# A change to a kernel

A Trainium2 kernel in raw Bass. Each change is traced through the code before it is run; then its result is given, and at the end why.

## The inputs

From the reference program:

~~~python
kernel_name = 'mk_gps_d1_gnn_r8_33d41a'
~~~

The reference program's inputs, by name, type and shape:

~~~text
x: float32 [6250, 256]
src: int32 [100000]
dst: int32 [100000]
L0_gnn_W: float32 [256, 256]
L0_mix_wq: float32 [256, 256]
L0_mix_bq: float32 [256]
L0_mix_wk: float32 [256, 256]
L0_mix_bk: float32 [256]
L0_mix_wv: float32 [256, 256]
L0_mix_bv: float32 [256]
L0_mix_wo: float32 [256, 256]
L0_mix_bo: float32 [256]
L0_ffn_Wr: float32 [256, 8]
L0_ffn_br: float32 [8]
L0_ffn_ln_g: float32 [8, 256]
L0_ffn_ln_b: float32 [8, 256]
L0_ffn_W1: float32 [8, 256, 1024]
L0_ffn_b1: float32 [8, 1024]
L0_ffn_W2: float32 [8, 1024, 256]
L0_ffn_b2: float32 [8, 256]
~~~

## The kernel

This version passes the check below. Parts that the changes do not touch are left out, as marked.

~~~python
import concourse.bass as bass
from concourse import mybir
from contextlib import ExitStack
F32, BF16, I32, I16 = mybir.dt.float32, mybir.dt.bfloat16, mybir.dt.int32, mybir.dt.int16
ALU = mybir.AluOpType
ACT = mybir.ActivationFunctionType
AX = mybir.AxisListType
P = 128
N_NODES = 6250
D = 256
KD = D // P
NT = -(-N_NODES // P)
LAST = N_NODES - (NT - 1) * P
# ... lines 14 to 44 left out
CPAD = CG * P
E = 8
TOPK = 2
H = 1024
# ... lines 49 to 55 stand in the diff
PC = 14
assert EC % NT == 0 and SORTN % (8 * GSTEPS) == 0 and NT % 4 == 1 and ST % 2 == 1
CT_DVE = 14
HG = 4
# ... lines 60 to 63 left out
assert PICKS % PC == 0 and PC % 2 == 0 and (PICKS // PC) % 2 == 1 and ST % 4 == 1
# ... lines 65 to 67 left out
        self.eng, self.sem, self.count = eng, sem, 0
    def add(self, ins):
        self.count += 1
        return ins.then_inc(self.sem, 1)
    def sync(self):
        self.eng.wait_ge(self.sem, self.count)
    def link(self, ins):
        self.add(ins)
        self.sync()
def when(eng, tick, sem, value):
    if not isinstance(value, int):
        eng.wait_ge(sem, value)
        eng.sem_inc(tick, 1)
    elif value > 0:
        eng.wait_ge(sem, value)
def tiles(eng, body, slots=2):
    for t in range(slots):
        body(t, t)
    with eng.Fori(1, NT // slots) as i:
# ... lines 87 to 90 left out
def gps_layer(nc, x, src, dst, src_rest, dst_rest, gnn_w, wq, bq, wkv, bkv, wo, bo,
              wr, br, ln_gT, ln_bT, w1, b1, w2, b2, out):
    ctx = ExitStack()
    with ctx:
        def sb(name, words, dt=F32):
            return ctx.enter_context(nc.sbuf_tensor(name, [P, words], dt))
        def sem(name):
            return ctx.enter_context(nc.semaphore(name))
        def dram(name, shape, dt):
            return nc.dram_tensor(name, shape, dt, kind="Internal").ap()
        table = dram("table", [NT * P, D], F32)
# ... lines 102 to 108 stand in the diff
        ACC = sb("ACC", (NT + 1) * D)
        CONST = sb("CONST", 4 * P)
        SMALL = sb("SMALL", 27 * 50)
        BIG = sb("BIG", 5650)
        S1, S2 = KD * NT * P, NT * D
        def piece(area, at, n, dt=F32):
            words = n if dt in (F32, I32) else (n + 1) // 2
            ap = area[:, at:at + words]
            return ap if dt == F32 else ap.bitcast(dt)
        def grid(area, at, a, b, dt=F32):
            return piece(area, at, a * b, dt).rearrange("p (a b) -> p a b", b=b)
        ident, iota, tri, ones = (CONST[:, k * P:(k + 1) * P] for k in range(4))
        acc = grid(ACC, 0, NT + 1, D)
        def small(k, n=NT, dt=F32):
            return piece(SMALL, 50 * k, n, dt)
        rstd, nmr, mask, dinv, junk = (small(k) for k in range(5))
        gate0, gate1 = small(5), small(6)
        bqc, pcol = small(9, KD), piece(SMALL, 452, 1)
        g_s, b_s = grid(SMALL, 454, KD, E), grid(SMALL, 470, KD, E)
        col = [small(k, 50) for k in range(10, 24)]
        sdeg, dinv2, var2 = small(7), small(8), small(0)
        stat_in, stat_root = grid(SMALL, 1000, 2, 50), grid(SMALL, 1100, 2, 50)
        unscale, rstd2, nmr2 = small(1), small(25), small(26)
        q_all = grid(W1A, 0, KD, NT * P)
        xr = grid(W2A, 0, NT, D)
        oh_lo = [grid(W1A, S1 + s * 1416, P, HB, BF16) for s in range(2)]
        oh_hi = [grid(W1A, S1 + s * 1416 + HB * P // 2, NT, HB, BF16) for s in range(2)]
        digits = grid(W2A, S2 + 1400, P, HB, BF16)
        bias3 = W1A[0:3, S1 + 2832:S1 + 2832 + 3 * D // 2].bitcast(BF16)
        ones_b = W1A[0:3, S1 + 3216:S1 + 3216 + P // 2].bitcast(BF16)
        bias_in3 = ACC[0:3, 0:3 * D]
        bias_rest = ACC[0:3, 3 * D:6 * D]
        bias_parts = [ACC[0:3, 6 * D + k * 3 * D // 2:6 * D + (k + 1) * 3 * D // 2].bitcast(BF16) for k in range(3)]
        bias_pick = [ACC[0:3, 12 * D + k:12 * D + k + 1] for k in range(3)]
        wkv_s, gw_s, wq_s = grid(BIG, 0, KD, 2 * D), grid(BIG, 1024, KD, D), grid(BIG, 1536, KD, D)
        xn = [piece(BIG, 2048 + 256 * s, D) for s in range(2)]
        xnT = [grid(BIG, 2560 + 256 * s, KD, P) for s in range(2)]
        ka, kb, kc = (piece(BIG, 3072 + 256 * k, D) for k in range(3))
        vbuf = grid(BIG, 3840, KD, P + 1)
        srcI, dstI, packed = (piece(W2A, S2 + k * EC, EC, I32) for k in range(3))
        group_of, lo_of, hi_of = (piece(W2A, S2 + 3 * EC + k * EC // 2, EC, BF16) for k in range(3))
        group_cmp = grid(W2A, S2 + 1000, CG, NGR - 1)
        row_no, row_place, *row_step = (piece(W2A, S2 + 1400 + NROWS * k, NROWS) for k in range(4))
# ... lines 152 to 154 left out
        stats_x = grid(BIG, 3072, NT, 6)
        zeros = W2A[:, S2 + 3528:S2 + 3528 + D]
        work = piece(BIG, 4098, SORTN)
        workI = piece(BIG, 4098, SORTN, I32)
        sorted_g, sorted_i = piece(BIG, 4962, GV), piece(BIG, 4962, GV, I32)
        stage_raw = [piece(BIG, 5034 + GV * s, GV, I32) for s in range(2)]
        row_at = [piece(BIG, 5178 + GR * s, GR, I32) for s in range(2)]
        row_all = piece(BIG, 5214, NROWS, I32)
        NF = SORTN - EC
        fill, fill_flat, fillI = grid(BIG, 5430, NGR, ROW - 1), piece(BIG, 5430, NF), piece(BIG, 5510, NF, I32)
        chunk_g = BIG[0:CG, 5440:5440 + P]
        chunk_w = BIG[0:CG, 5568:5568 + P // UNROLL]
        chunk_wI = BIG[0:CG, 5600:5600 + P // UNROLL].bitcast(I32)
        head_mask, wo_s = piece(W1A, S1, P), grid(W1A, S1 + P, KD, D)
        NH = P // DEPTH
        kv_ext = grid(W1A, S1 + 640, KD, P + NH)
        ksum = piece(W1A, S1 + 1152, KD)
        q_neg, q_exp, q_relu = (piece(W1A, S1 + 1200 + 256 * k, D) for k in range(3))
        mixed, mixedT = piece(W1A, S1 + 1968, D), grid(W1A, S1 + 2224, KD, P)
        q_den = piece(W1A, S1 + 2480, KD * NH)
        raw, src_u, dst_u, same = (piece(BIG, 1024 * k, CPAD, I32) for k in range(4))
        raw3 = grid(BIG, 0, CG, P, I32)
        lo_f, dst_f, same_f = piece(BIG, 1024, CPAD), piece(BIG, 2048, CPAD), piece(BIG, 3072, CPAD)
        G = [grid(BIG, UNROLL * D * s, UNROLL, D) for s in range(BATCHES)]
        dst_T, lo_neg = piece(W2A, S2, CHUNKS, I32), piece(W2A, S2 + CHUNKS, CHUNKS)
        OH = [grid(area, at, UNROLL, GN) for area, at in ((BIG, 4098), (W2A, S2 + 2 * CHUNKS))]
        group_row = W2A[0:1, S2 + 2976:S2 + 2976 + CPAD // UNROLL].bitcast(I32)
        iota2 = piece(W2A, S2 + 3232, GN)
        idx_s = [piece(W2A, S2 + 3784 + UNROLL * s, UNROLL, I32) for s in range(BATCHES)]
        NE = NT * E
        R0 = KD * H * 4 + E * D
        logits, pick0, pick1, both, tmp, rank, totals, runs = (grid(W1A, R0 + NE * k, NT, E) for k in range(8))
        xs2 = [grid(BIG, 512 * s, 2, D) for s in range(4)]
        x2T = [grid(BIG, 2048 + 512 * s, 2 * KD, P) for s in range(4)]
        wr_s, br_s = grid(BIG, 5448, KD, E), piece(BIG, 5464, E)
        stats2 = grid(BIG, 5150, NT, 6)
        expert_m8 = grid(BIG, 4192, NT, E)
        exp_tot, exp_tiles, exp_base, slot_e, exp_i = (piece(BIG, 4592 + 16 * k, E) for k in range(5))
        expI = piece(BIG, 4680, E, I32)
        pc_digits = grid(BIG, 0, P, PC, BF16)
        pc_at = [grid(BIG, 896 * (1 + s), P, PC, BF16) for s in range(2)]
        pc_tile = [grid(BIG, 2688 + 736 * s, ST, PC, BF16) for s in range(2)]
# ... lines 197 to 207 stand in the diff
        b2_all = piece(W1A, KD * H * 4, E * D)
# ... lines 209 to 217 stand in the diff
        consts_ready = sem("consts_ready")
        pads_set = sem("pads_set")
        edges_in, x_in_s, weights_in = sem("edges_in"), sem("x_in"), sem("weights_in")
        cleared_edges = sem("cleared_edges")
# ... lines 222 to 245 left out
        x2T_ps, x2T_ready, logit_ps = sem("x2T_ps"), sem("x2T_ready"), sem("logit_ps")
        res_ready, pc_rows = sem("res_ready"), sem("pc_rows")
        pick_ready, gap_ready, gap_exp, ranks_ps, places_ready = (
            sem("pick_ready"), sem("gap_ready"), sem("gap_exp"), sem("ranks_ps"), sem("places_ready"))
# ... lines 250 to 261 stand in the diff
            sp.dma_start(srcI[:, 0:FULL], src).then_inc(edges_in, 16)
            sp.dma_start(dstI[:, 0:FULL], dst).then_inc(edges_in, 16)
            sp.wait_ge(pads_set, 1)
            with nc.allow_non_contiguous_dma(reason="one edge per partition"):
# ... lines 266 to 270 left out
            sp.dma_start(xr[0:LAST, NT - 1, :], x[(NT - 1) * P:N_NODES, :]).then_inc(x_in_s, 16)
            sp.dma_start(wkv_s, wkv.rearrange("(k p) n -> p k n", p=P)).then_inc(weights_in, 16)
            sp.dma_start(gw_s, gnn_w.rearrange("(k p) n -> p k n", p=P)).then_inc(weights_in, 16)
            sp.dma_start(wq_s, wq.rearrange("(k p) n -> p k n", p=P)).then_inc(weights_in, 16)
            sp.dma_start(bqc, bq).then_inc(weights_in, 16)
            sp.wait_ge(consts_ready, 1)
# ... lines 277 to 282 stand in the diff
                sp.wait_ge(table_ready, k + 1)
                ts_ = slice(k * TPART, (k + 1) * TPART)
                sp.dma_start(table.rearrange("(t p) d -> p t d", p=P)[:, ts_, :], acc[:, ts_, :]).then_inc(table_out, 16)
            sp.dma_start(wo_s, wo.rearrange("(k p) n -> p k n", p=P)).then_inc(wo_in, 16)
# ... lines 287 to 298 left out
            sp.dma_start(b2_all, b2.rearrange("e (o n) -> o (e n)", o=1).to_broadcast([P, E * D])).then_inc(b2_in, 16)
            sp.wait_ge(cleared_edges, 16)
            sp.wait_ge(added, BATCHES * STEPS * UNROLL)
            for j in range(NPAIR):
                n = min(2, NT - 2 * j)
                sp.wait_ge(xs_ready, 2 * j + n)
                sp.dma_start(token_x[2 * j * P:(2 * j + n) * P, :].rearrange("(t p) d -> p t d", p=P), xs2[j % 4][:, 0:n, :]
                             ).then_inc(xs_out[j % 4], 16)
            sp.dma_start(W2A[:, :].rearrange("p (e c n) -> p e c n", e=E, c=KH),
# ... lines 308 to 314 left out
            def expert_of(t):
                return nc.sync.value_load(expert_row[0:1, bass.ds(t, 1)], min_val=0, max_val=E - 1)
            def load_w1(t, s):
                e = expert_of(t)
                when(sp, tk_s, hid_ps, t - 3)
# ... lines 320 to 346 stand in the diff
            ch.add(pool.memset(zeros, 0.0))
            ch.sync()
            pool.sem_inc(consts_ready, 1)
            ch.add(pool.memset(ident, 0.0))
# ... lines 351 to 354 left out
            ch.add(pool.iota(pcol, pattern=[[0, 1]], base=0, channel_multiplier=1, allow_small_or_imprecise_dtypes=True))
            ch.add(pool.iota(junk, pattern=[[0, NT]], base=SLOTS, channel_multiplier=1, allow_small_or_imprecise_dtypes=True))
            ch.sync()
            ch.add(pool.affine_select(out=ident, in_=ident, compare_op=ALU.not_equal, fill=1.0, base=0,
# ... lines 359 to 361 left out
            ch.add(pool.affine_select(out=mask[:, NT - 1:NT], in_=mask[:, NT - 1:NT], compare_op=ALU.is_ge, fill=0.0,
                                      base=LAST - 1, pattern=[[0, 1]], channel_multiplier=-1))
            ch.sync()
            pool.sem_inc(consts_ready, 1)
            ch.add(pool.memset(ones_b, 1.0))
            for k in range(3):
                ch.add(pool.tensor_scalar(bias_pick[k], pcol[0:3, :], float(k), None, ALU.is_equal, ALU.bypass))
# ... lines 369 to 379 left out
            pool.sem_inc(bias3_ready, 1)
# ... lines 381 to 383 left out
            for g in range(1, NBK):
                ch.link(pool.tensor_scalar(row_step[g % 2], row_no, col[4][:, g:g + 1], col[3][:, g:g + 1], ALU.is_ge, ALU.mult))
                ch.link(pool.tensor_tensor(row_place, row_place, row_step[g % 2], ALU.add))
            ch.link(pool.tensor_copy(row_all, row_place))
            pool.sem_inc(rows_ready, 1)
            pool.wait_ge(cleared_edges, 16)
            def scatter_group(g, s):
                when(pool, tk_g, stage_ready, g + 1)
                for j in range(GR):
                    pool.indirect_dma_start(edge_rows, bass.IndirectOffsetOnAxis(ap=row_at[s][:, j:j + 1], axis=0),
                                            stage_raw[s][:, ROW * j:ROW * (j + 1)], None).then_inc(scat[s], 16)
            with pool.Fori(0, NG // 2) as i:
# ... lines 396 to 398 left out
            def gather_batch(n, h):
                when(pool, tk_g, idx_ready, n + 1)
                for u in range(UNROLL):
                    if u % 2 == 0:
                        when(pool, tk_g, seg, (n - BATCHES) * UNROLL + u + 2)
                    pool.indirect_dma_start(G[h][:, u, :], None, table,
                                            bass.IndirectOffsetOnAxis(ap=idx_s[h][:, u:u + 1], axis=0)).then_inc(gath[h][u // 2], 16)
            for h in range(BATCHES):
                gather_batch(h, h)
            with pool.Fori(1, STEPS) as i:
                for h in range(BATCHES):
# ... lines 410 to 432 stand in the diff
            def tt(o, a, b, op):
                return dve.tensor_tensor(o, a, b, op)
            def ts(o, a, s1, op0, s2=None, op1=ALU.bypass):
                return dve.tensor_scalar(o, a, s1, s2, op0, op1)
# ... lines 437 to 442 left out
            dve.sem_inc(pads_set, 1)
# ... lines 444 to 453 left out
            dve.sem_inc(group_of_ready, 1)
            ch.link(tt(packed, srcI, dstI, ALU.is_equal))
# ... lines 456 to 458 left out
            ch.link(dve.scalar_tensor_tensor(out=lo_of, in0=packed, scalar=float(2 * P), in1=dstI, op0=ALU.mult, op1=ALU.add))
            cnt, need, nrow, off_step, rs, nch, cb, off, t0 = col[0:9]
            nI = small(19, 50, I32)
            with dve.Fori(0, CT_DVE // 7) as i:
                for u in range(7):
                    t = i * 7 + u
                    dve.tensor_scalar(eq_scratch[u % 2], group_of, iota[:, bass.ds(t, 1)], None, ALU.is_equal, ALU.add,
                                      accum_out=cnt[:, bass.ds(t, 1)])
                    if u != 0:
                        dve.drain()
# ... lines 469 to 471 left out
            ch.link(ts(nI[:, 0:NGR], cnt[:, 0:NGR], float(ROW - 1), ALU.add))
            ch.link(ts(nI[:, 0:NGR], nI[:, 0:NGR], ROW.bit_length() - 1, ALU.logical_shift_right))
            ch.link(dve.tensor_copy(nrow[:, 0:NGR], nI[:, 0:NGR]))
            ch.add(dve.scalar_tensor_tensor(out=need[:, 0:NGR], in0=nrow[:, 0:NGR], scalar=float(ROW), in1=cnt[:, 0:NGR],
                                            op0=ALU.mult, op1=ALU.subtract))
            ch.link(dve.reduce_sum(t0[:, 0:1], nrow[:, 0:NGR], axis=AX.X))
            ch.link(ts(nrow[:, NGR:NBK], t0[:, 0:1], -1.0, ALU.mult, float(NROWS), ALU.add))
            dve.sem_inc(counts_ready, 1)
            for j in range(ROW - 1):
                ch.add(ts(fill[:, :, j], need[:, 0:NGR], float(j), ALU.is_gt))
            ch.add(ts(t0[:, 0:NGR], iota[:, 0:NGR], -1.0, ALU.mult, float(NGR), ALU.add))
# ... lines 483 to 485 left out
            ch.add(ts(fill_flat[:, 0:nf], fill_flat[:, 0:nf], -1.0, ALU.mult, float(NGR), ALU.add))
            ch.add(dve.memset(fill_flat[:, nf:NF], float(NGR)))
            ch.sync()
            ch.link(ts(fillI, fill_flat, float(GN * ((1 << CODE) + 1)), ALU.mult))
            ch.add(ts(workI[:, EC:SORTN], fillI, MASK, ALU.bitwise_xor, FLAG, ALU.bitwise_or))
            dve.wait_ge(prefix_ready, 1)
            nb = slice(0, NBK)
            ch.link(ts(nI[:, nb], B[6][:, 64:64 + NBK], float(RPC - 1), ALU.add))
# ... lines 494 to 499 left out
            ch.link(dve.scalar_tensor_tensor(out=off[:, nb], in0=cb[:, nb], scalar=float(RPC), in1=rs[:, nb],
# ... lines 501 to 503 left out
            dve.sem_inc(offsets_ready, 1)
# ... lines 505 to 517 left out
            def onehots(t, s):
# ... lines 519 to 522 left out
                tt(oh_hi[s], digits[:, 0:NT, :], hi, ALU.is_equal).then_inc(oh_ready, 1)
            def sort_group(g, s, first, hist):
                for u in range(GSTEPS):
                    eight = sorted_g[:, 8 * u:8 * u + 8]
                    dve.max(eight, work)
                    dve.drain()
# ... lines 529 to 531 left out
                    dve.drain()
# ... lines 533 to 536 left out
                dve.tensor_copy(row_at[s], row_all[:, bass.ds(g * GR, GR)]).then_inc(stage_ready, 1)
                dve.drain()
            dve.wait_ge(x_in_s, 32)
            with dve.Fori(0, NT // 7) as i:
                for u in range(7):
                    t = i * 7 + u
                    dve.bn_stats(stats_x[:, bass.ds(t, 1), :], xr[:, bass.ds(t, 1), :]).then_inc(bn_done, 1)
# ... lines 544 to 546 left out
            dve.sem_inc(std_in, 1)
# ... lines 548 to 550 left out
            dve.sem_inc(norm_ready, 1)
# ... lines 552 to 559 left out
            dve.sem_inc(cgroup_ready, 1)
# ... lines 561 to 576 left out
            dve.sem_inc(cgroup_row, 1)
            ch.link(ts(col[9][:, 0:NT], B[5][:, 0:NT], 1.0, ALU.add))
            dve.sem_inc(std_in, 1)
# ... lines 580 to 599 left out
            dve.sem_inc(kvbd_ready, 1)
            def divide(t):
# ... lines 602 to 606 left out
                dve.drain()
                dve.reciprocal(q_den, q_den)
                dve.drain()
                tt(mixed.rearrange("p (g h d) -> p g h d", g=KD, h=NH), res[:, :, 0:P].rearrange("p g (h d) -> p g h d", h=NH),
                   den.unsqueeze(3).to_broadcast([P, KD, NH, DEPTH]), ALU.mult).then_inc(q_mixed, 1)
            def add_attention(t):
                dve.drain()
# ... lines 614 to 617 left out
            def add_inputs(t):
                dve.drain()
# ... lines 620 to 630 left out
            dve.sem_inc(unpacked, 1)
# ... lines 632 to 637 left out
            dve.sem_inc(unp_out, 1)
# ... lines 639 to 641 left out
            def add_sums(n):
                word = groups_of(n)
                for u in range(UNROLL):
# ... lines 645 to 647 left out
                    dve.drain()
# ... lines 649 to 673 left out
            dve.drain()
            dve.wait_ge(q_added, NT)
            def statistics(g):
                for t in g:
                    dve.bn_stats(stats2[:, t:t + 1, :], acc[:, t:t + 1, :])
                dve.drain()
            def variances(g):
                part = slice(g.start, g.stop)
                st6, n = stats2[:, part, :], len(g)
                sums, dm, var = small(18)[:, part], small(19)[:, part], var2[:, part]
# ... lines 684 to 686 left out
                dve.drain()
                dve.scalar_tensor_tensor(out=dm, in0=dm, scalar=0.25, in1=dm, op0=ALU.mult, op1=ALU.mult)
                dve.drain()
                dve.scalar_tensor_tensor(out=var, in0=var, scalar=1.0 / D, in1=dm, op0=ALU.mult, op1=ALU.add)
                dve.drain()
                tt(var, var, dinv2[:, part], ALU.mult)
                dve.drain()
                ts(stat_in[:, 1, part], var, LN_EPS, ALU.add)
                ts(stat_in[:, 0, part], var, 1.0 + LN_EPS, ALU.mult, LN_EPS * LN_EPS, ALU.add)
                dve.drain()
                dve.sem_inc(std_in, 1)
            def scales(k, g):
                part = slice(g.start, g.stop)
                dve.wait_ge(std_out, k + 3)
                dve.reciprocal(rstd2[:, part], stat_root[:, 0, part])
                dve.drain()
                tt(rstd2[:, part], rstd2[:, part], dinv[:, part], ALU.mult)
                dve.drain()
                dve.scalar_tensor_tensor(out=nmr2[:, part], in0=small(18)[:, part], scalar=-0.5, in1=rstd2[:, part],
                                         op0=ALU.mult, op1=ALU.mult)
                dve.drain()
                dve.sem_inc(norm2_ready, 1)
            statistics(LGROUPS[0])
            variances(LGROUPS[0])
            for k, g in enumerate(LGROUPS):
# ... lines 712 to 719 left out
            ch.link(ts(slot_e, iota[:, 0:E], -float(E), ALU.add))
# ... lines 721 to 727 left out
            for k, (top, pick) in enumerate(((best, pick0), (second, pick1))):
                ch.link(dve.tensor_reduce(top, logits, axis=AX.X, op=ALU.max))
                ch.link(tt(tmp, logits, top.unsqueeze(2).to_broadcast(full), ALU.is_equal))
                ch.link(tt(tmp, tmp, expert_m8, ALU.mult))
                ch.link(dve.tensor_reduce(which, tmp, axis=AX.X, op=ALU.min))
                ch.link(tt(pick, expert_m8, which.unsqueeze(2).to_broadcast(full), ALU.is_equal))
# ... lines 734 to 737 left out
            dve.sem_inc(pick_ready, 1)
            ch.link(tt(second, second, best, ALU.subtract))
            dve.sem_inc(gap_ready, 1)
# ... lines 741 to 752 left out
            ch.link(ts(expI, exp_tot, float(P - 1), ALU.add))
# ... lines 754 to 757 left out
            ch.link(ts(slot_e[:, 0:E - 1], exp_i[:, 0:E - 1], pcol, ALU.is_le))
            ch.link(dve.reduce_sum(exp_tot[:, 0:1], slot_e[:, 0:E - 1], axis=AX.X))
            ch.link(dve.tensor_copy(slot_eI, exp_tot[:, 0:1]))
            dve.sem_inc(slot_e_ready, 1)
            ch.link(ts(exp_base, exp_base, float(P), ALU.mult))
# ... lines 763 to 766 left out
            for c, pick in enumerate((pick0, pick1)):
                pf = col[13][:, 0:NT]
                ch.link(tt(tmp, rank, pick, ALU.mult))
                ch.link(dve.tensor_reduce(pf, tmp, axis=AX.X, op=ALU.add))
                ch.link(tt(pf, pf, mask, ALU.mult))
                ch.link(tt(pf, pf, junk, ALU.add))
                if c:
                    ch.link(dve.scalar_tensor_tensor(out=pf, in0=inv, scalar=float(P), in1=pf, op0=ALU.mult, op1=ALU.add))
                ch.link(dve.tensor_copy(slotI[:, c * NT:(c + 1) * NT], pf))
            for s in range(4):
# ... lines 777 to 783 stand in the diff
            ch.add(ts(digitI, slotI, P - 1, ALU.bitwise_and))
            ch.add(dve.tensor_copy(pc_digits, iota.unsqueeze(2).to_broadcast([P, P, PC])))
            ch.sync()
            ch.link(dve.tensor_copy(slot_at, digitI))
            ch.link(ts(digitI, slotI, 7, ALU.logical_shift_right))
            ch.link(dve.tensor_copy(slot_tile, digitI))
            def slot_digits(g, s):
                def cols(a, rows):
                    return a[:, bass.ds(g * PC, PC)].unsqueeze(1).to_broadcast([P, rows, PC])
                when(dve, tk_v, pc_used, g - 1)
                tt(pc_at[s], pc_digits, cols(slot_at, P), ALU.is_equal)
                tt(pc_tile[s], pc_digits[:, 0:ST, :], cols(slot_tile, ST), ALU.is_equal)
                dve.drain()
                dve.sem_inc(pc_ready, 1)
                tt(pc_tokens[s][:, 0:ST, :], pc_tile[s], cols(pick_col, ST), ALU.mult)
                dve.drain()
                dve.sem_inc(pc_ready, 1)
# ... lines 801 to 827 stand in the diff
                e = expert_of(t)
                when(dve, tk_v, xsT_ps, t + 1)
                when(dve, tk_v, hid_ps, t - 1)
                for k in range(KD):
                    last = ts(x_inT[s][:, k, :], B[6][:, s * D + k * P:s * D + (k + 1) * P], g_s[:, k, bass.ds(e, 1)], ALU.mult,
                              b_s[:, k, bass.ds(e, 1)], ALU.add)
                last.then_inc(xsT_ready, 1)
# ... lines 835 to 870 stand in the diff
            def cp(o, i, fn=ACT.Copy, **kw):
                return nc.scalar.activation(o, i, fn, **kw)
            act.wait_ge(group_of_ready, 1)
            for k in range(NGR - CT_DVE + 1):
                cp(sign_scratch[k % 2], group_of, ACT.Sign, bias=sign_bias[:, k:k + 1], accum_out=signs[:, k:k + 1])
                if k:
                    act.drain()
            act.sem_inc(signs_ready, 1)
# ... lines 879 to 882 left out
            def normalize(t, s):
                when(act, tk_a, t_ready, t - 1)
                xt = xr[:, bass.ds(t, 1), :].rearrange("p o d -> p (o d)")
                cp(xn[s], xt, ACT.Identity, scale=rstd[:, bass.ds(t, 1)], bias=nmr[:, bass.ds(t, 1)]).then_inc(xn_ready, 1)
            def transposed(t, s):
                when(act, tk_a, t_ready, t + 1)
                when(act, tk_a, hq_ready, t - 1)
                cp(xnT[s], B[0][:, s * D:(s + 1) * D].rearrange("p (g n) -> p g n", g=KD)).then_inc(xnT_ready, 1)
            def keys_values(t):
                when(act, tk_a, kv_ready, t + 1)
                when(act, tk_a, kv_done, t)
                cp(ka, B[1][:, 0:D], ACT.Relu, scale=-1.0)
                cp(kc, B[1][:, 0:D], ACT.Relu)
                act.drain()
                cp(kb, ka, ACT.Exp, scale=-1.0)
                m = mask[:, bass.ds(t, 1)]
# ... lines 899 to 901 left out
                act.drain()
                act.sem_inc(kvfm_ready, 1)
            def features_queries(t):
                when(act, tk_a, hq_ready, t + 1)
                cp(acc[:, bass.ds(t, 1), :].rearrange("p o d -> p (o d)"), B[2][:, 0:D])
                for g in range(KD):
                    last = cp(q_all[:, g, bass.ds(t * P, P)], B[2][:, D + g * P:D + (g + 1) * P], ACT.Identity,
# ... lines 909 to 919 left out
            with act.Fori(1, NT // 2) as i:
# ... lines 921 to 927 left out
            def query_terms(t, part):
                qt = q_all[:, :, bass.ds(t * P, P)]
                g3 = lambda a: a.rearrange("p (g n) -> p g n", g=KD)
                if part == 0:
                    when(act, tk_a, q_ps, t)
                    cp(g3(q_neg), qt, ACT.Relu, scale=-1.0)
                elif part == 1:
                    cp(g3(q_relu), qt, ACT.Relu)
                else:
                    act.drain()
                    cp(q_exp, q_neg, ACT.Exp, scale=-1.0).then_inc(q_terms, 1)
            def transposed_mix(t):
                when(act, tk_a, q_mixedT_ps, t + 1)
                when(act, tk_a, q_out, t)
                cp(mixedT, B[4][:, 0:D].rearrange("p (g n) -> p g n", g=KD)).then_inc(q_mixedT, 1)
            def indices(n, h):
                for half in gath[h]:
                    when(act, tk_a, half, (n - h) * (32 // BATCHES))
                act.copy(idx_s[h], dst_T[:, bass.ds(n * UNROLL, UNROLL)]).then_inc(idx_ready, 1)
            def onehots(n, h):
                when(act, tk_a, seg, (n - 1) * UNROLL)
                for u in range(UNROLL):
                    cp(OH[h % 2][:, u, :], iota2, ACT.Abs, bias=lo_neg[:, bass.ds(n * UNROLL + u, 1)])
                act.drain()
# ... lines 952 to 963 left out
            with act.Fori(1, NT) as i:
                index_step(i)
            index_step(NT)
            with act.Fori(NT + 1, STEPS - 1) as i:
# ... lines 968 to 980 left out
            def roots(k):
                part = slice(LGROUPS[k].start, LGROUPS[k].stop)
                act.wait_ge(std_in, k + 3)
                cp(stat_root[:, :, part], stat_in[:, :, part], ACT.Sqrt).then_inc(std_out, 1)
            roots(0)
            for k, g in enumerate(LGROUPS):
                act.wait_ge(norm2_ready, k + 1)
                for t in g:
# ... lines 989 to 992 left out
                    cp(xs2[j % 4][:, t % 2, :], acc[:, t, :], ACT.Identity, scale=rstd2[:, t:t + 1], bias=nmr2[:, t:t + 1]
# ... lines 994 to 1001 left out
            cp(gate1, col[11][:, 0:NT], ACT.Exp).then_inc(gap_exp, 1)
            for g in range(PICKS // PC):
# ... lines 1004 to 1006 left out
                cp(pc_tokens[g % 2][:, ST:2 * ST, :], pc_tile[g % 2], scale=row_1).then_inc(pc_rows, 1)
            for t in range(NT):
                last = cp(acc[:, t, :], acc[:, t, :], scale=dinv[:, t:t + 1])
            last.then_inc(res_ready, 1)
            act.wait_ge(lnb_in, 48)
            act.wait_ge(slot_e_in, 16)
            def expert(t, s):
                e = nc.scalar.value_load(expert_row[0:1, bass.ds(t, 1)], min_val=0, max_val=E - 1)
                when(act, tk_a, hid_ps, t + 1)
                when(act, tk_a, y_ps, t - 1)
                for c in range(KH):
# ... lines 1018 to 1045 stand in the diff
            pe.wait_ge(consts_ready, 2)
            pe.wait_ge(counts_ready, 1)
            mm(B[6][:, 0:NBK], tri, col[2][:, 0:NBK], start=True, stop=True)
            mm(B[6][:, 64:64 + NBK], ones, col[2][:, 0:NBK], start=True, stop=True).then_inc(prefix_ready, 1)
            pe.wait_ge(bias3_ready, 1)
            pe.wait_ge(weights_in, 64)
            zb = zeros.bitcast(BF16)
            mm(B[3][:, 0:P + 1], zeros[:, 0:P], zeros[:, 0:P + 1], start=True, stop=False)
            mm(B[4][:, 0:P + 1], zeros[:, 0:P], zeros[:, 0:P + 1], start=True, stop=False)
            mm(B[5][:, 0:NT], zb[:, 0:P], zb[:, 0:NT], start=True, stop=False)
            def transpose_x(t, s):
                when(pe, tk_t, xn_ready, t + 1)
                when(pe, tk_t, xnT_ready, t - 1)
                for k in range(KD):
                    last = nc.tensor.transpose(B[0][:, s * D + k * P:s * D + (k + 1) * P], xn[s][:, k * P:(k + 1) * P], ident)
                last.then_inc(t_ready, 1)
            def keys_values(t, s):
                when(pe, tk_t, xnT_ready, t + 1)
                when(pe, tk_t, kvfm_ready, t)
# ... lines 1065 to 1068 left out
            def features_queries(t, s):
                when(pe, tk_t, proj_out, t)
# ... lines 1071 to 1077 left out
            def sum_kv(t):
                when(pe, tk_t, kvfm_ready, t + 1)
# ... lines 1080 to 1091 left out
            def histogram(t, s):
                when(pe, tk_t, oh_ready, t + 1)
# ... lines 1094 to 1099 left out
            with pe.Fori(HG // 2, NT // 2) as i:
# ... lines 1101 to 1105 left out
            mm(B[3][:, 0:P + 1], zeros[:, 0:P], zeros[:, 0:P + 1], start=False, stop=True)
            mm(B[4][:, 0:P + 1], zeros[:, 0:P], zeros[:, 0:P + 1], start=False, stop=True)
            mm(B[5][:, 0:NT], zb[:, 0:P], zb[:, 0:NT], start=False, stop=True).then_inc(sums_done, 1)
            pe.wait_ge(cgroup_ready, 1)
            nc.tensor.transpose(B[6][0:CG, 128:256], col[10][:, 0:CG], ident).then_inc(cgroup_T, 1)
            pe.wait_ge(unpacked, 1)
            for k in range(4):
                f = (dst_f, lo_f)[k // 2]
                for j in range(4):
                    c = (k % 2) * 4 + j
                    last = nc.tensor.transpose(B[k][:, j * P:(j + 1) * P], f[:, c * P:(c + 1) * P], ident)
# ... lines 1117 to 1127 left out
            def transpose_mix(t):
                when(pe, tk_t, q_mixed, t + 1)
                for g in range(KD):
                    last = nc.tensor.transpose(B[4][:, g * P:(g + 1) * P], mixed[:, g * P:(g + 1) * P], ident)
                last.then_inc(q_mixedT_ps, 1)
            def mix_out(t):
                when(pe, tk_t, q_mixedT, t + 1)
                when(pe, tk_t, q_added, t)
# ... lines 1136 to 1139 left out
            def sum_chunks(n, h):
                when(pe, tk_t, onehot_ready, n + 1)
                for u in range(UNROLL):
                    when(pe, tk_t, added, (n - 1) * UNROLL + u + 1)
                    if u % 2 == 0:
                        when(pe, tk_t, gath[h][u // 2], (n - h) * (32 // BATCHES) + 32)
# ... lines 1146 to 1162 left out
            with pe.Fori(1, NT) as i:
                sum_step(i)
            sum_step(NT)
            with pe.Fori(NT + 1, STEPS) as i:
# ... lines 1167 to 1169 left out
            def transpose_x2(j):
# ... lines 1171 to 1174 left out
                for k in range(n * KD):
                    last = nc.tensor.transpose(B[j % 4][:, k * P:(k + 1) * P], xs2[j % 4][:, k // KD, k % KD * P:(k % KD + 1) * P], ident)
# ... lines 1177 to 1194 left out
            mm(B[5][:, 0:2 * ST], zero_row[:, 0:P], zero_row[:, 0:2 * ST], start=True, stop=False)
            for g in range(PICKS // PC):
                pe.wait_ge(pc_ready, 2 * g + 2)
                pe.wait_ge(pc_rows, g + 1)
                for c in range(PC):
# ... lines 1200 to 1205 stand in the diff
                return nc.tensor.value_load(expert_row[0:1, bass.ds(t, 1)], min_val=0, max_val=E - 1)
            def inputs(t, s):
                when(pe, tk_t, xs_in[s], (t - s) * 4 + 16)
                when(pe, tk_t, xsT_ready, t - 1)
                for k in range(KD):
                    last = nc.tensor.transpose(B[6][:, s % 2 * D + k * P:s % 2 * D + (k + 1) * P],
                                               x_in[s][:, k * P:(k + 1) * P], ident)
                last.then_inc(xsT_ps, 1)
            def first_product(t, s4):
                s = s4 % 2
                when(pe, tk_t, xsT_ready, t + 1)
                when(pe, tk_t, w1_in[s4], (t - s4) * 4 + 16)
                when(pe, tk_t, hid_ready, t - 1)
                for c in range(KH):
                    for k in range(KD):
                        last = mm(B[2 * s + c // 4][:, c % 4 * P:(c % 4 + 1) * P], w1_buf[s4][:, k, c * P:(c + 1) * P],
                                  x_inT[s][:, k, :], start=k == 0, stop=k == KD - 1)
# ... lines 1223 to 1229 stand in the diff
                              start=k == 0, stop=k == KH - 1)
                last.then_inc(y_ps, 1)
            def step(t, s):
                if not isinstance(t, int) or t + 1 < ST:
                    first_product(t + 1, (s + 1) % 4)
# ... lines 1235 to 1240 stand in the diff
            step(0, 0)
            with pe.Fori(0, ST // 4 - 1) as i:
                for u in range(4):
                    step(i * 4 + 1 + u, (1 + u) % 4)
            for t in range(ST - 4, ST):
                step(t, t % 4)
def kernel(x, src, dst, L0_gnn_W, L0_mix_wq, L0_mix_bq, L0_mix_wk, L0_mix_bk, L0_mix_wv, L0_mix_bv, L0_mix_wo,
# ... lines 1248 to 1253 left out
    arrays = {
# ... lines 1255 to 1257 left out
        "wkv": np.concatenate([np.asarray(L0_mix_wk), np.asarray(L0_mix_wv)], axis=1),
# ... lines 1259 to 1266 left out
    out = nc.dram_tensor("out_dram", (N_NODES, D), F32, kind="ExternalOutput").ap()
# ... lines 1268 to 1270 left out
~~~

## The check

Each version is built for the chip and then run in the instruction-level simulator with its race detector on. The run must end, and the outputs must be finite and agree with the reference within bounds. A version can fail by a data race, a semaphore race, a deadlock, NaN or inf, wrong values, a read of memory that it has not written, or a refusal by the build. The simulator fills memory that was never written with NaN and refuses most reads of bytes that still belong to an earlier tile. The race detector takes semaphore waits and drains, with what follows from them, as order. Queue order serves between TensorE's matmuls and transposes, except in the row-tile case below; on another engine it does not order a compute instruction's write after an earlier compute instruction's read, whatever the distance. It also counts as data races, when nothing orders them, two engines on one PSUM bank and 32-partition quadrant, reads included; two matmuls from different row tiles of one tiling mode into one bank and quadrant; and two Pool instructions in which different Q7 cores both read or both write the same 16 partitions, the cores being counted from each operand's start partition. A wait on an engine's compute instruction covers its earlier compute instructions. Most reads of SBUF or PSUM bytes last written under another tensor's name are refused, padding included.

## Change 1, to the kernel above

~~~diff
--- before.py
+++ after.py
@@ -49,7 +49,6 @@
 KH = H // P
 ST = (N_NODES * TOPK - E) // P + E
 SLOTS = ST * P
-OPARTS = [slice(a, b) for a, b in zip((0, 3, 8, 15, 22, 29, 36, 42, 46), (3, 8, 15, 22, 29, 36, 42, 46, NT))]
 LGROUPS = [range(a, b) for a, b in zip((0, 6, 16, 32), (6, 16, 32, NT))]
 NPAIR = (NT + 1) // 2
 PICKS = TOPK * NT
@@ -102,7 +101,8 @@
         edge_rows = dram("edge_rows", [CPAD * RPC, ROW], I32)
         chunk_groups = dram("chunk_groups", [CPAD // UNROLL], I32)
         token_x = dram("token_x", [NT * P, D], F32)
-        pick_y = dram("pick_y", [PICKS * P + 2 * P, D], F32)
+        sums = dram("sums", [(NT + 1) * P, D], F32)
+        gates = dram("gates", [(PICKS + 1) * P, 1], F32)
         slot_experts = dram("slot_experts", [P], I32)
         W1A = sb("W1A", E * KD * H)
         W2A = sb("W2A", E * KH * D)
@@ -197,11 +197,11 @@
         pc_tokens = [grid(W1A, R0 + 8 * NE + 1472 * s, 2 * ST, PC, BF16) for s in range(2)]
         slotI, digitI = piece(BIG, 4900, PICKS, I32), piece(BIG, 5000, PICKS, I32)
         slot_at, slot_tile, pick_col = (piece(BIG, 5100 + 50 * k, PICKS, BF16) for k in range(3))
-        row_1, dump_row = piece(BIG, 5250, 1), piece(BIG, 5251, 1)
+        row_1, dump_row, dump_pick = piece(BIG, 5250, 1), piece(BIG, 5251, 1), piece(BIG, 5252, 1)
         zero_row = BIG[0:1, 5260:5260 + ST].bitcast(BF16)
-        row_f, tok_f, unused, unused_at, parity = (piece(BIG, 110 * k, ST) for k in range(5))
-        slot_token, x_idx = piece(SMALL, 700, ST, I32), [piece(SMALL, 810 + s, 1, I32) for s in range(4)]
-        slot_row, y_idx = piece(SMALL, 0, ST, I32), [piece(SMALL, 814 + s, 1, I32) for s in range(4)]
+        row_f, tok_f, unused, unused_at, pick_f = (piece(BIG, 110 * k, ST) for k in range(5))
+        gates_T = BIG[0:NT, 5376:5376 + TOPK * P]
+        slot_token, slot_row, slot_pick = piece(SMALL, 700, ST, I32), piece(SMALL, 0, ST, I32), piece(SMALL, 490, ST, I32)
         slot_eI = piece(BIG, 4690, 1, I32)
         b1_s = piece(SMALL, 600, E * KH)
         w1_buf = [grid(W1A, KD * H * s, KD, H) for s in range(4)]
@@ -209,9 +209,9 @@
         x_in = [piece(area, at + 256 * s, D) for area, at in ((BIG, 0), (SMALL, 820)) for s in range(2)]
         x_inT = [grid(BIG, 512 + 256 * s, KD, P) for s in range(2)]
         hidT = [grid(BIG, 3072 + H * s, KH, P) for s in range(2)]
-        y_out = [piece(BIG, 5120, D), piece(ACC, NT * D, D)]
+        y_out = [piece(BIG, 5120, D), piece(BIG, 5376, D)]
+        y_plain, slot_gate = piece(BIG, 1024, D), piece(BIG, 1280, ST)
         expert_row = tri[0:1, 0:P].bitcast(I32)
-        y_first, y_second = grid(W1A, 0, NT, D), grid(W2A, 0, NT, D)
         B = [ctx.enter_context(nc.psum_tensor(f"B{k}", [P, 512], F32)) for k in range(8)]
         tk_v, tk_a, tk_t, tk_g, tk_s = (sem(n) for n in ("tk_v", "tk_a", "tk_t", "tk_g", "tk_s"))
         dve_steps, act_steps, pool_steps = sem("dve_steps"), sem("act_steps"), sem("pool_steps")
@@ -250,12 +250,12 @@
         slot_e_ready, slot_e_out, slot_e_in = sem("slot_e_ready"), sem("slot_e_out"), sem("slot_e_in")
         xs_ready, xs_out = sem("xs_ready"), [sem(f"xs_out{s}") for s in range(4)]
         pc_ready, pc_used, tokens_ps, slots_ready, zero_ready = sem("pc_ready"), sem("pc_used"), sem("tokens_ps"), sem("slots_ready"), sem("zero_ready")
-        x_idx_ready = sem("x_idx_ready")
+        gates_ready, gates_T_ps, gates_T_ready, gates_out = sem("gates_ready"), sem("gates_T_ps"), sem("gates_T_ready"), sem("gates_out")
+        rows_known, gate_in, sums_set = sem("rows_known"), [sem(f"gate_in{s}") for s in range(4)], sem("sums_set")
         xs_in, xsT_ps, xsT_ready = [sem(f"xs_in{s}") for s in range(4)], sem("xsT_ps"), sem("xsT_ready")
         hid_ps, hid_ready = sem("hid_ps"), sem("hid_ready")
-        y_ps, y_ready, y_sent = sem("y_ps"), sem("y_ready"), [sem("y_sent0"), sem("y_sent1")]
-        y_idx_ready, picks_in, o_ready, o_sent = (
-            sem("y_idx_ready"), [sem(f"picks_in{k}") for k in range(len(OPARTS))], sem("o_ready"), sem("o_sent"))
+        y_ps, y_free, y_ready, y_sent = sem("y_ps"), sem("y_free"), sem("y_ready"), [sem("y_sent0"), sem("y_sent1")]
+        o_sent = sem("o_sent")
         block = ctx.enter_context(nc.Block())
         @block.sync
         def _(sp):
@@ -277,6 +277,7 @@
             sp.dma_start(edge_rows.rearrange("(p a) r -> p (a r)", p=P).rearrange("p (m z) -> p m z", z=D),
                          zeros.bitcast(I32).rearrange("p (m z) -> p m z", m=1).to_broadcast([P, CPAD * P // P // D, D])
                          ).then_inc(cleared_edges, 16)
+            sp.dma_start(gates.rearrange("(c p) o -> c (p o)", p=P)[PICKS:PICKS + 1, :], zeros[0:1, 0:P]).then_inc(gates_out, 16)
             sp.wait_ge(cgroup_row, 1)
             sp.dma_start(chunk_groups.rearrange("(j p) -> j p", p=P // UNROLL), chunk_wI).then_inc(cgroup_out, 16)
             for k in range(TPARTS):
@@ -320,27 +321,20 @@
                 sp.dma_start(w1_buf[s], w1[bass.ds(e, 1), :, :].rearrange("o (k p) n -> p (o k) n", p=P)).then_inc(w1_in[s], 16)
             for t in range(4):
                 load_w1(t, t)
+            sp.wait_ge(gates_T_ready, 1)
+            sp.dma_start(gates[0:PICKS * P, :].rearrange("(c t p) o -> t c (p o)", c=TOPK, t=NT),
+                         gates_T.rearrange("t (c p) -> t c p", c=TOPK)).then_inc(gates_out, 16)
+            sp.wait_ge(res_ready, 1)
+            sp.dma_start(sums.rearrange("(t p) d -> p t d", p=P), acc).then_inc(sums_set, 16)
             with sp.Fori(1, ST // 4) as i:
                 for s in range(4):
                     load_w1(i * 4 + s, s)
             load_w1(ST - 1, 0)
             sp.wait_ge(y_sent[0], 16 * (ST // 2 + 1))
             sp.wait_ge(y_sent[1], 16 * (ST // 2))
-            def by_tile(rows, first, tiles_):
-                a, b = tiles_.start, min(tiles_.stop, NT - 1)
-                parts = [(slice(0, P), slice(a, b), rows[first + a * P:first + b * P, :])]
-                if tiles_.stop == NT:
-                    parts.append((slice(0, LAST), slice(b, NT), rows[first + b * P:first + b * P + LAST, :]))
-                return parts
-            for k, part in enumerate(OPARTS):
-                for first, y in ((0, y_first), (NT * P, y_second)):
-                    for p, t, rows in by_tile(pick_y, first, part):
-                        sp.dma_start(y[p, t, :], rows.rearrange("(t p) d -> p t d", t=t.stop - t.start)).then_inc(picks_in[k], 16)
-            for k, part in enumerate(OPARTS):
-                sp.wait_ge(o_ready, k + 1)
-                for p, t, rows in by_tile(out, 0, part):
-                    sp.dma_start(rows.rearrange("(t p) d -> p t d", t=t.stop - t.start), y_first[p, t, :]).then_inc(o_sent, 16)
-            sp.wait_ge(o_sent, 16 * (len(OPARTS) + 1))
+            sp.dma_start(out.rearrange("(p a) d -> p (a d)", p=125), sums[0:N_NODES, :].rearrange("(p a) d -> p (a d)", p=125)
+                         ).then_inc(o_sent, 16)
+            sp.wait_ge(o_sent, 16)
         @block.gpsimd
         def _(pool):
             ch = Chain(pool, pool_steps)
@@ -410,23 +404,35 @@
                     gather_batch(i * BATCHES + h, h)
             for s in range(4):
                 pool.wait_ge(xs_out[s], 16 * ((NPAIR + 3 - s) // 4))
-            def gather_x(t, s):
-                when(pool, tk_g, x_idx_ready, t + 1)
-                pool.indirect_dma_start(x_in[s], None, token_x,
-                                        bass.IndirectOffsetOnAxis(ap=x_idx[s], axis=0)).then_inc(xs_in[s], 16)
-            def scatter_y(t, s):
-                when(pool, tk_g, y_idx_ready, t + 1)
-                when(pool, tk_g, y_ready, t + 1)
-                pool.indirect_dma_start(pick_y, bass.IndirectOffsetOnAxis(ap=y_idx[s], axis=0),
-                                        y_out[s % 2], None).then_inc(y_sent[s % 2], 16)
-            for t in range(5):
-                gather_x(t, t % 4)
-            with pool.Fori(0, ST // 4 - 1) as i:
-                for s in range(4):
-                    scatter_y(i * 4 + s, s)
-                    gather_x(i * 4 + s + 5, (s + 1) % 4)
-            for t in range(ST - 5, ST):
-                scatter_y(t, t % 4)
+            def gather_x(t):
+                if t >= 4:
+                    pool.wait_ge(xsT_ps, t - 3)
+                pool.indirect_dma_start(x_in[t % 4], None, token_x,
+                                        bass.IndirectOffsetOnAxis(ap=slot_token[:, t:t + 1], axis=0)).then_inc(xs_in[t % 4], 16)
+            def gather_gate(t):
+                pool.indirect_dma_start(slot_gate[:, t:t + 1], None, gates,
+                                        bass.IndirectOffsetOnAxis(ap=slot_pick[:, t:t + 1], axis=0)).then_inc(gate_in[t % 4], 16)
+            def scatter_y(t):
+                pool.wait_ge(y_ready, t + 1)
+                if t >= 1:
+                    pool.wait_ge(y_sent[(t - 1) % 2], 16 * ((t + 1) // 2))
+                pool.indirect_dma_start(sums, bass.IndirectOffsetOnAxis(ap=slot_row[:, t:t + 1], axis=0),
+                                        y_out[t % 2], None, compute_op=ALU.add).then_inc(y_sent[t % 2], 16)
+            pool.wait_ge(slots_ready, 1)
+            for t in range(4):
+                gather_x(t)
+            pool.wait_ge(rows_known, 1)
+            pool.wait_ge(gates_out, 32)
+            for t in range(3):
+                gather_gate(t)
+            gather_x(4)
+            pool.wait_ge(sums_set, 16)
+            for t in range(ST):
+                scatter_y(t)
+                if t + 3 < ST:
+                    gather_gate(t + 3)
+                if t + 5 < ST:
+                    gather_x(t + 5)
         @block.vector
         def _(dve):
             ch = Chain(dve, dve_steps)
@@ -777,7 +783,8 @@
                 dve.wait_ge(xs_out[s], 16 * ((NPAIR + 3 - s) // 4))
             ch.add(dve.tensor_copy(pick_col, iota[:, 0:PICKS]))
             ch.add(ts(row_1, pcol, 1.0, ALU.add))
-            ch.add(ts(dump_row, pcol, float(PICKS * P + 1), ALU.add))
+            ch.add(ts(dump_row, pcol, float(NT * P + 1), ALU.add))
+            ch.add(ts(dump_pick, pcol, float(PICKS * P + 1), ALU.add))
             ch.add(dve.memset(zero_row, 0.0))
             ch.sync()
             dve.sem_inc(zero_ready, 1)
@@ -801,27 +808,31 @@
             dve.wait_ge(slot_e_out, 16)
             for g in range(PICKS // PC):
                 slot_digits(g, g % 2)
-            dve.wait_ge(tokens_ps, 1)
-            ch.link(ts(row_f, B[5][:, 0:ST], float(P), ALU.mult))
-            ch.link(tt(row_f, row_f, B[5][:, ST:2 * ST], ALU.add))
-            ch.add(dve.memset(parity[:, 0:ST:2], 0.0))
-            ch.add(dve.memset(parity[:, 1:ST:2], float(P)))
-            ch.link(ts(unused, row_f, 0.0, ALU.is_equal))
-            ch.add(dve.scalar_tensor_tensor(out=unused_at, in0=parity, scalar=dump_row, in1=unused, op0=ALU.add, op1=ALU.mult))
-            ch.add(ts(row_f, row_f, -1.0, ALU.add))
-            ch.sync()
-            ch.link(tt(row_f, row_f, unused_at, ALU.add))
-            ch.add(dve.tensor_copy(slot_row, row_f))
-            ch.add(ts(tok_f, row_f, float(NT * P), ALU.is_ge, -float(NT * P), ALU.mult))
-            ch.sync()
-            ch.link(tt(tok_f, tok_f, row_f, ALU.add))
-            ch.link(ts(tok_f, tok_f, float(NT * P - 1), ALU.min))
-            ch.link(dve.tensor_copy(slot_token, tok_f))
-            dve.sem_inc(slots_ready, 1)
             dve.wait_ge(gap_exp, 1)
             ch.link(ts(gate0, gate1, 1.0, ALU.add))
             ch.link(dve.reciprocal(gate0, gate0))
             ch.link(tt(gate1, gate1, gate0, ALU.mult))
+            dve.sem_inc(gates_ready, 1)
+            dve.wait_ge(tokens_ps, 1)
+            ch.link(ts(row_f, B[5][:, 0:ST], float(P), ALU.mult))
+            ch.link(tt(row_f, row_f, B[5][:, ST:2 * ST], ALU.add))
+            ch.add(ts(tok_f, row_f, float(NT * P + 1), ALU.is_ge, -float(NT * P), ALU.mult))
+            ch.add(ts(unused, row_f, 0.0, ALU.is_equal))
+            ch.add(ts(pick_f, row_f, -1.0, ALU.add))
+            ch.sync()
+            ch.link(tt(tok_f, tok_f, pick_f, ALU.add))
+            ch.link(ts(row_f, tok_f, 0.0, ALU.max))
+            ch.link(dve.tensor_copy(slot_token, row_f))
+            dve.sem_inc(slots_ready, 1)
+            ch.add(dve.scalar_tensor_tensor(out=tok_f, in0=unused, scalar=dump_row, in1=tok_f, op0=ALU.mult, op1=ALU.add))
+            ch.add(dve.scalar_tensor_tensor(out=pick_f, in0=unused, scalar=dump_pick, in1=pick_f, op0=ALU.mult, op1=ALU.add))
+            ch.sync()
+            ch.add(dve.tensor_copy(slot_row, tok_f))
+            ch.add(dve.tensor_copy(slot_pick, pick_f))
+            ch.sync()
+            dve.sem_inc(rows_known, 1)
+            dve.wait_ge(gates_T_ps, 1)
+            dve.tensor_copy(gates_T, B[6][0:NT, 0:TOPK * P]).then_inc(gates_T_ready, 1)
             def expert_of(t):
                 return nc.vector.value_load(expert_row[0:1, bass.ds(t, 1)], min_val=0, max_val=E - 1)
             def inputs(t, s):
@@ -835,36 +846,28 @@
             def outputs(t, s):
                 e = expert_of(t)
                 when(dve, tk_v, y_ps, t + 1)
-                when(dve, tk_v, y_sent[s], (t - s) * 8)
-                tt(y_out[s], B[7][:, 0:D], b2_all[:, bass.ds(e * D, D)], ALU.add).then_inc(y_ready, 1)
+                tt(y_plain, B[7][:, 0:D], b2_all[:, bass.ds(e * D, D)], ALU.add).then_inc(y_free, 1)
+                dve.drain()
+                when(dve, tk_v, gate_in[s], (t - s) * 4 + 16)
+                when(dve, tk_v, y_sent[s % 2], (t - s % 2) * 8)
+                ts(y_out[s % 2], y_plain, slot_gate[:, bass.ds(t, 1)], ALU.mult).then_inc(y_ready, 1)
+                dve.drain()
             def step(t, s):
                 if not isinstance(t, int) or t + 2 < ST:
-                    inputs(t + 2, s)
+                    inputs(t + 2, s % 2)
                 outputs(t, s)
             dve.wait_ge(slot_e_in, 16)
             dve.wait_ge(lnb_in, 48)
             dve.wait_ge(b2_in, 16)
             inputs(0, 0)
             inputs(1, 1)
-            for t in range(3):
-                step(t, t % 2)
-            with dve.Fori(1, ST // 2 - 1) as i:
-                step(i * 2 + 1, 1)
-                step(i * 2 + 2, 0)
-            for t in range(ST - 2, ST):
-                step(t, t % 2)
-            def weigh(t, y, gate, onto):
-                return dve.scalar_tensor_tensor(out=y_first[:, t, :], in0=y[:, t, :], scalar=gate[:, t:t + 1], in1=onto[:, t, :],
-                                                op0=ALU.mult, op1=ALU.add)
-            dve.wait_ge(res_ready, 1)
-            for k, part in enumerate(OPARTS):
-                dve.wait_ge(picks_in[k], 32 if part.stop < NT else 64)
-                for t in range(part.start, part.stop):
-                    weigh(t, y_first, gate0, acc)
-                dve.drain()
-                for t in range(part.start, part.stop):
-                    last = weigh(t, y_second, gate1, y_first)
-                last.then_inc(o_ready, 1)
+            for t in range(4):
+                step(t, t)
+            with dve.Fori(1, ST // 4 - 1) as i:
+                for s in range(4):
+                    step(i * 4 + s, s)
+            for t in range(ST - 5, ST):
+                step(t, t % 4)
         @block.scalar
         def _(act):
             ch = Chain(act, act_steps)
@@ -1018,28 +1021,13 @@
                     last = cp(hidT[s][:, c, :], B[2 * s + c // 4][:, c % 4 * P:(c % 4 + 1) * P], ACT.Gelu,
                               bias=b1_s[:, bass.ds(e * KH + c, 1)])
                 last.then_inc(hid_ready, 1)
-            def index(t, s):
-                when(act, tk_a, xsT_ps, t - 3)
-                act.copy(x_idx[s], slot_token[:, bass.ds(t, 1)]).then_inc(x_idx_ready, 1)
-            def y_index(t, s):
-                when(act, tk_a, y_sent[s % 2], (t - s % 2) * 8 - 16)
-                act.copy(y_idx[s], slot_row[:, bass.ds(t, 1)]).then_inc(y_idx_ready, 1)
-            act.wait_ge(slots_ready, 1)
-            for t in range(4):
-                index(t, t)
-            index(4, 0)
             for t in range(4):
                 expert(t, t % 2)
-                y_index(t, t)
-                index(t + 5, (t + 1) % 4)
             with act.Fori(1, ST // 4 - 1) as i:
                 for s in range(4):
                     expert(i * 4 + s, s % 2)
-                    y_index(i * 4 + s, s)
-                    index(i * 4 + s + 5, (s + 1) % 4)
             for t in range(ST - 5, ST):
                 expert(t, t % 2)
-                y_index(t, t % 4)
         @block.tensor
         def _(pe):
             mm = nc.tensor.matmul
@@ -1200,6 +1188,10 @@
                     last = mm(B[5][:, 0:2 * ST], pc_at[g % 2][:, :, c], pc_tokens[g % 2][:, :, c], start=False, stop=False)
                 last.then_inc(pc_used, 1)
             mm(B[5][:, 0:2 * ST], zero_row[:, 0:P], zero_row[:, 0:2 * ST], start=False, stop=True).then_inc(tokens_ps, 1)
+            pe.wait_ge(gates_ready, 1)
+            for c, gate in enumerate((gate0, gate1)):
+                last = nc.tensor.transpose(B[6][0:NT, c * P:(c + 1) * P], gate, ident)
+            last.then_inc(gates_T_ps, 1)
             pe.wait_ge(slot_e_in, 16)
             pe.wait_ge(w2_in, 16)
             def expert_of(t):
@@ -1223,7 +1215,7 @@
                 last.then_inc(hid_ps, 1)
             def second_product(t, s):
                 e = expert_of(t)
-                when(pe, tk_t, y_ready, t)
+                when(pe, tk_t, y_free, t)
                 when(pe, tk_t, hid_ready, t + 1)
                 for k in range(KH):
                     last = mm(B[7][:, 0:D], hidT[s][:, k, :], W2A[:, bass.ds(e * (KH * D) + k * D, D)],
@@ -1235,6 +1227,7 @@
                 if not isinstance(t, int) or t + 2 < ST:
                     inputs(t + 2, (s + 2) % 4)
                 second_product(t, s % 2)
+            pe.wait_ge(gates_T_ready, 1)
             inputs(0, 0)
             first_product(0, 0)
             inputs(1, 1)
~~~

### Trace

1. Hunks in order.
 - OPARTS goes.
 - `pick_y` becomes `sums` [(NT+1)*P, D] and `gates` [(PICKS+1)*P, 1].
 - New views: `dump_pick`, `pick_f`, `gates_T`, `slot_pick`, `y_plain`, `slot_gate`; `y_out[1]` moves to BIG 5376; `x_idx`, `y_idx`, `y_first`, `y_second` go.
 - New semaphores: gates_ready, gates_T_ps, gates_T_ready, gates_out, rows_known, gate_in[4], sums_set, y_free.
 - SP: a zero DMA into the last row of `gates`, a `gates` DMA, a `sums` DMA and one final output DMA.
 - Pool: unrolled gathers of x and gates, and scatters that add.
 - DVE: gate arithmetic moves up, slot arithmetic is rewritten, `gates_T` is copied out of B[6], and outputs are scaled.
 - Act: index copies go. PE: two transposes of the gates into B[6], and `y_free` replaces `y_ready`.

2. Sizes. N_NODES = 6250 gives NT = 49, PICKS = 98, NT*P = 6272. ST = 12492 // 128 + 8 = 97 + 8 = 105. `sums` has 6400 rows and `gates` 12672.

3. Row arithmetic. `row_f` holds pick + 1, or 0 for an unused slot. A second pick has row_f from 6273, so `is_ge` at `NT * P + 1` subtracts 6272. An unused slot has tok_f = -1 and, with dump_row = p + 6273, goes to row 6272 + p of `sums`. pick_f = -1 plus p + 12545 gives 12544 + p, the last row of `gates`. All are in bounds, and the dump rows are distinct within one DMA, as the Trainium skill's DMA page demands for a scatter that accumulates.

4. The early release of the gathers. DVE runs
`ch.link(dve.tensor_copy(slot_token, row_f))`
`dve.sem_inc(slots_ready, 1)`
and only afterwards the two `scalar_tensor_tensor` that read `unused`, update `tok_f` and update `pick_f`, then the two copies, then `rows_known`. Pool runs `pool.wait_ge(slots_ready, 1)` and `gather_x(0)` to `gather_x(3)` before `pool.wait_ge(rows_known, 1)`. Do the targets share bytes with those operands?
 - `row_f, tok_f, unused, unused_at, pick_f = piece(BIG, 110 * k, ST)`: tok_f is BIG 110 to 214, unused 220 to 324, pick_f 440 to 544.
 - `x_in = [piece(area, at + 256 * s, D) for area, at in ((BIG, 0), ...)`: x_in[0] is BIG 0 to 255, x_in[1] is BIG 256 to 511.
 So gather 0 writes all of tok_f and part of unused, and gather 1 writes the rest of unused and most of pick_f.

5. Does a line close that? gather_x has a wait only for `t >= 4`. The one semaphore Pool took, slots_ready, covers DVE's instructions up to the copy into `slot_token`. The DVE instructions behind it wait only on DVE's own chain, and nothing there waits on `xs_in`. In the old code `slots_ready` came after every use of `row_f`, `tok_f` and `unused`; the diff moved it in front of three operands still in use. The DMA writes and the DVE reads and writes of BIG 110 to 214 are therefore unordered on every schedule. This is a fault. With gathered features in tok_f the scatter rows would also be garbage.

6. The zero DMA into `gates`. Its source is `zeros[0:1, 0:P]`, in W2A at S2 + 3528, and it increments `gates_out`. SP's later `sp.dma_start(W2A[:, :]...` overwrites W2A. The last printed waits ahead of it are `cleared_edges` at 16, `added` and the xs_ready ones. cleared_edges belongs to the DMA issued before the new one, and DMAs on one queue complete in no guaranteed order by the Trainium skill's DMA page, so that wait does not cover the new read. gates_out is waited on only by Pool, later. In practice the tiny read ends long before, but on the printed lines nothing orders it with the W2 load: a second race. Left-out SP lines show no sign of a wait on the new semaphore.

7. Gates path. `gates_ready` follows the linked product into gate1. PE transposes [128, 49] into B[6][0:49, ...]; DVE copies after gates_T_ps, and PE's `inputs(0, 0)` into B[6] waits for `gates_T_ready`. `gates_T` is BIG 5376 to 5631, inside 5650. y_out[1] overlays it, but DVE first writes that at t = 1 after gate_in[1], which follows Pool's `gates_out` at 32, reached only when both DMAs are done. This holds.

8. slot_gate is BIG 1280 to 1384, inside pc_at[0]; its first write follows rows_known, hence tokens_ps. y_plain, BIG 1024 to 1279, is DVE's own, also after tokens_ps. slot_pick is SMALL 490 to 594, over col[0] and col[1]; their last readers are partly left out, so no finding rests there.

9. Scatter order. t = 1 waits y_sent[0] at 16, t = 2 y_sent[1] at 16, t = 3 y_sent[0] at 32, t = 104 y_sent[1] at 832 of 832. Accumulating DMAs are thus one at a time, which the lost-update rule needs. Accumulation goes out from Pool, the engine allowed it. `sums_set` follows the load of `sums` from acc; acc tile 49's first write is in left-out lines.

10. Trip counts and deadlock. DVE: 0 to 3, then i = 1 to 24 for t = 4 to 99, then 100 to 104. gate_in[s] wants 16 at t = 0 to 3 and 32 at t = 4; gate 3 is gathered after scatter 0, gate 4 after scatter 1. Scatter 0 needs inputs up to x 2, and x 0 to 4 are already gathered; x 5 wants xsT_ps at 2. Progress holds. `y_free` releases B[7] after DVE's read, in place of y_ready.

11. Ranking. No refusal by the build appears in the new operands. The first fault met is the overlap of `gather_x(0)` and `gather_x(1)` with tok_f, unused and pick_f, certain because no wait separates them; the unawaited read of `zeros` against the W2 load is a second of the same kind. The forecast is a data race in SBUF, reported before any wrong number reaches the output.

Verdict before the run: it fails with a data race (chance of passing: 4 in 100).

### Result

The version failed with a data race.

~~~text
RaceCondition: Single-core race (core 0)
WRITE(BIG) without proper synchronization with prior op READ(BIG) which is DVE instruction #1814, but this WRITE is only synchronized with DVE instructions through #1813. The current op is SDMA packets on SWDGE queue 0 (qPoolDynamic) engines 0,1,2,3,4,5,6,7,8,9,10,11,12,13,14,15 (#1096 on engine 0).
Prior Instruction I-4631 : DVE TensorScalarPtr out=[dt.float32@BIG_set+110:[[5650, 128], [1, 105]]] in=[dt.float32@BIG_set+220:[[5650, 128], [1, 105]], dt.float32@BIG_set+5251:[[5650, 128], [1, 1]], dt.float32@BIG_set+110:[[5650, 128], [1, 105]]] op0=AluOpType.mult reverse0=False op1=AluOpType.add reverse1=False apply_transpose=False is_tensor_scalar_addr=False is_scalar_tensor_tensor=True is_tensor_tensor_scan=False negate_second_output=False  update:S[dve_steps]++1
Current Instruction I-799 :  PL DMACopy out=[dt.float32@BIG_set:[[5650, 128], [1, 256]]] in=[dt.float32@token_x_set:[[256, 6272], [1, 256]], dt.int32@SMALL_set+700:[[1350, 128], [1, 1]], R[Pool_last_index_797]] queue=qPoolDynamic mode=Copy oob_is_err=True cce_op=AluOpType.bypass single_packet=False ant_dge_precooked=False  update:S[xs_in0]+=16
~~~

## Trying a fix

Steps 4 and 5: DVE #1814 reads `tok_f` (BIG+110) and `unused` (BIG+220); `gather_x(0)`'s write (`xs_in0`) is covered only through #1813. Moving the operands clear of `x_in` keeps the early `slots_ready`. Step 6's `zeros` read needs a `gates_out` wait.

~~~diff
--- before.py
+++ after.py
@@ -200,5 +200,5 @@
         row_1, dump_row, dump_pick = piece(BIG, 5250, 1), piece(BIG, 5251, 1), piece(BIG, 5252, 1)
         zero_row = BIG[0:1, 5260:5260 + ST].bitcast(BF16)
-        row_f, tok_f, unused, unused_at, pick_f = (piece(BIG, 110 * k, ST) for k in range(5))
+        row_f, tok_f, unused, unused_at, pick_f = (piece(BIG, 512 + 110 * k, ST) for k in range(5))
         gates_T = BIG[0:NT, 5376:5376 + TOPK * P]
         slot_token, slot_row, slot_pick = piece(SMALL, 700, ST, I32), piece(SMALL, 0, ST, I32), piece(SMALL, 490, ST, I32)
@@ -300,4 +300,5 @@
             sp.dma_start(b2_all, b2.rearrange("e (o n) -> o (e n)", o=1).to_broadcast([P, E * D])).then_inc(b2_in, 16)
             sp.wait_ge(cleared_edges, 16)
+            sp.wait_ge(gates_out, 16)
             sp.wait_ge(added, BATCHES * STEPS * UNROLL)
             for j in range(NPAIR):
~~~

The operands now span BIG 512 to 1056, clear of `x_in[0]` and `x_in[1]`. They overlay `pc_digits` and `pc_at[0]`, finished by `tokens_ps`, and later `x_inT` and `y_plain`, which DVE itself writes after its syncs. `gates_out` at 16 can only mean the zero DMA, since the second increment is issued after that wait. The main remaining risk is `acc` tile 49, whose first write is likely in left-out lines, and left-out readers of `slot_pick`'s bytes. Chance of passing: 70 in 100.

The patched version passed the check.

The run confirms the move as a cure in the simulator; the patched version was not run on a chip. The early release stays, and no overlap is given up for it. No run tested the `gates_out` wait alone. "Step 6's `zeros` read needs a `gates_out` wait" is likely false: the later `table` DMAs and `added` likely order that read already, so this hunk likely adds more order than needed.

## Why change 1 failed

The rule is from the Trainium skill's architecture page: engines run independently, and unsynchronised access to the same memory is a real hazard. A release covers what comes before it only. Before the change, `slots_ready` came after every use of the operands, Act waited on it and made the index copies, and Pool's gathers waited on `x_idx_ready`, so the last use of the operands came before any gather. A chip could scatter and gather by garbage rows. Not run.

The trace in hindsight. The forecast was right, and steps 4 and 5 decided it.

Step 6 is likely false where it says "nothing orders it with the W2 load: a second race", and step 11 repeats the claim. Within one queue of one DMA engine, a later packet's write comes after an earlier packet's read. The `table` DMAs come later on SP's queue and, at 128 partitions, use all 16 engines, and the `added` wait likely follows their completion. That chain rests partly on left-out lines, and the run does not decide it, since the patched version adds a wait there.

Steps 8 and 9 left doubts about `col` readers and tile 49 of `acc`; the patched version settles them for the simulator only.

To carry over. When a semaphore release is moved up, list the bytes that the releasing engine still reads or writes after it. Compare them with the bytes that the released work writes, and the engine's later writes also with the bytes that this work reads. An overlap needs another order, or other bytes.
